# A change to a kernel

A Trainium2 kernel in raw Bass. Each change is traced through the code before it is run; then its result is given, and at the end why.

## The inputs

From the reference program:

~~~python
kernel_name = 'mk_rec_standalone_d1_rec_r8_655b7a'
_drawn_inputs = setup_inputs
def setup_inputs(seed: int=0):
    np.random.seed(seed)
    _w = jnp.asarray
    def _rec_inputs():
        import jax
        import jax.numpy as jnp
        _rk = jax.random.key(seed)
        r_x = jax.random.randint(jax.random.fold_in(_rk, 1), (2048, 24), 0, 1000, jnp.int32)
        return r_x
    r_x = _rec_inputs()
    def _L0_rec_setup():
        import jax, jax.numpy as jnp
        import numpy as np
        FIELD_DIMS = [1000] * 24
        OFFSETS = np.concatenate([[0], np.cumsum(FIELD_DIMS)[:-1]]).astype(np.int64)
        NUM_FIELDS = len(FIELD_DIMS)
        EMBED_DIM = 128
        N_ATT_LAYERS = 3
        N_HEADS = 2
        key = jax.random.key(seed)
        ks = jax.random.split(key, 10)
        B = 2048
        F, E = (NUM_FIELDS, EMBED_DIM)
        D = F * E
        x = jax.random.randint(ks[0], (B, F), 0, 1000, dtype=jnp.int64)
        emb_table = jax.random.normal(ks[1], (sum(FIELD_DIMS), E), jnp.float32) * 0.05
        Wq = jax.random.normal(ks[2], (N_ATT_LAYERS, E, E), jnp.float32) * (1.0 / np.sqrt(E))
        Wk = jax.random.normal(ks[3], (N_ATT_LAYERS, E, E), jnp.float32) * (1.0 / np.sqrt(E))
        Wv = jax.random.normal(ks[4], (N_ATT_LAYERS, E, E), jnp.float32) * (1.0 / np.sqrt(E))
        final_w = jax.random.normal(ks[5], (D, 1), jnp.float32) * 0.0001
        W1 = jax.random.normal(ks[6], (D, 32), jnp.float32) * (1.0 / np.sqrt(D))
        b1 = jnp.zeros((32,), jnp.float32)
        W2 = jax.random.normal(ks[7], (32, 32), jnp.float32) * (1.0 / np.sqrt(32))
        b2 = jnp.zeros((32,), jnp.float32)
        W3 = jax.random.normal(ks[8], (32, 1), jnp.float32) * (1.0 / np.sqrt(32))
        b3 = jnp.zeros((1,), jnp.float32)
        return dict(x=x, emb_table=emb_table, Wq=Wq, Wk=Wk, Wv=Wv, final_w=final_w, W1=W1, b1=b1, W2=W2, b2=b2, W3=W3, b3=b3)
    _L0_rec_all = _L0_rec_setup()
    _L0_rec_in = {k: v for k, v in _L0_rec_all.items() if k in ('emb_table', 'Wq', 'Wk', 'Wv', 'final_w', 'W1', 'b1', 'W2', 'b2', 'W3', 'b3')}
    del _L0_rec_all
    return {'r_x': r_x, 'L0_rec_emb_table': _L0_rec_in['emb_table'], 'L0_rec_Wq': _L0_rec_in['Wq'], 'L0_rec_Wk': _L0_rec_in['Wk'], 'L0_rec_Wv': _L0_rec_in['Wv'], 'L0_rec_final_w': _L0_rec_in['final_w'], 'L0_rec_W1': _L0_rec_in['W1'], 'L0_rec_b1': _L0_rec_in['b1'], 'L0_rec_W2': _L0_rec_in['W2'], 'L0_rec_b2': _L0_rec_in['b2'], 'L0_rec_W3': _L0_rec_in['W3'], 'L0_rec_b3': _L0_rec_in['b3']}
def setup_inputs(seed=0):
    import zlib
    import numpy as np
    out = dict(_drawn_inputs(seed))
    spreads = {'L0_rec_b1': (0.0, 0.8), 'L0_rec_b2': (0.0, 0.8)}
    factors = {'L0_rec_emb_table': 8.0,
     'L0_rec_Wq': 8.0,
     'L0_rec_Wk': 8.0,
     'L0_rec_Wv': 8.0,
     'L0_rec_final_w': 8.0,
     'L0_rec_W1': 8.0,
     'L0_rec_W2': 8.0,
     'L0_rec_W3': 8.0}
    for name, (base, spread) in spreads.items():
        noise = np.random.default_rng([zlib.crc32(name.encode()), seed]).standard_normal(out[name].shape)
        drawn = base * np.exp(spread * noise) if base else spread * noise
        out[name] = jnp.asarray(drawn.astype(out[name].dtype))
    for name, factor in factors.items():
        out[name] = (out[name] * factor).astype(out[name].dtype)
    return out
~~~

## The kernel

This version passes the check below.

~~~python
import concourse.bass as bass
from concourse import mybir
from contextlib import ExitStack
def attention_recommender_kernel(
    nc: bass.Bass,
    x: bass.AP,
    emb_table: bass.AP,
    Wq: bass.AP,
    Wk: bass.AP,
    Wv: bass.AP,
    final_w: bass.AP,
    W1: bass.AP,
    b1: bass.AP,
    W2: bass.AP,
    b2: bass.AP,
    W3: bass.AP,
    b3: bass.AP,
    consts: bass.AP,
    out: bass.AP,
):
    fp32 = mybir.dt.float32
    i32 = mybir.dt.int32
    f32r = mybir.dt.float32r
    ALU = mybir.AluOpType
    ACT = mybir.ActivationFunctionType
    AX = mybir.AxisListType
    B, F = x.shape
    E = emb_table.shape[1]
    L = Wq.shape[0]
    HID = W1.shape[1]
    H = 2
    DH = E // H
    P = 128
    Q = 32
    QB = P // Q
    SB = 16
    T = SB // QB
    NS = 4
    ITB = NS * SB
    NI = B // ITB
    JOBS = L * NS
    LAST = NI - 1
    ROWS = SB * F
    GPS = ROWS // P
    NG = B * F // P
    PREP = JOBS - NS
    DNN0 = 4
    DNN_SLOTS = 3
    FM = F // QB
    CH = 512
    x_rows = x.rearrange("b f -> (b f)").rearrange("(c n p) -> n c p", c=NG // P, p=P)
    w1_v = W1.rearrange("(f e) h -> e f h", f=F)
    fw_v = final_w.rearrange("(f e) o -> f (e o)", f=F)
    ctx = ExitStack()
    with ctx:
        def sb(name, shape, dt=fp32):
            return ctx.enter_context(nc.sbuf_tensor(name, shape, dt))
        def pb(name, shape):
            return ctx.enter_context(nc.psum_tensor(name, shape, fp32))
        def sem(name):
            return ctx.enter_context(nc.semaphore(name))
        cst = sb("cst", [P, P + HID + 3])
        ident = cst[:, 0:P]
        fold = cst[:, P:P + HID]
        field_base = cst[:, P + HID:P + HID + 3]
        wq_sb = sb("wq_sb", [P, L, E])
        wk_sb = sb("wk_sb", [P, L, E])
        wv_sb = sb("wv_sb", [P, L, E])
        wqT = sb("wqT", [P, L, E])
        wkT = sb("wkT", [P, L, E])
        mT_high = sb("mT_high", [P, L, H, E], f32r)
        mT_low = sb("mT_low", [P, L, H, E], f32r)
        w1_sb = sb("w1_sb", [P, F, HID])
        fw_rows = sb("fw_rows", [F, E])
        fwT = sb("fwT", [P, F])
        b1_sb = sb("b1_sb", [P, 1])
        b2_sb = sb("b2_sb", [P, 1])
        b3_sb = sb("b3_sb", [P, 1])
        w2_blocks = sb("w2_blocks", [P, P])
        w3_col = sb("w3_col", [P, 1])
        w3_blocks = sb("w3_blocks", [P, P])
        ones = sb("ones", [P, Q])
        x_int = sb("x_int", [P, NG // P, P], i32)
        x_f = sb("x_f", [P, NG // P, P])
        ids = sb("ids", [P, NG], i32)
        ids_now = sb("ids_now", [P, NS * GPS], i32)
        rows = sb("rows", [P, NS * GPS, E])
        eT = sb("eT", [P, NS, SB, Q])
        attT = sb("attT", [P, NS, SB, Q])
        high = sb("high", [P, 2, ROWS], f32r)
        low = sb("low", [P, 2, ROWS], f32r)
        keys = sb("keys", [P, H, SB, F])
        values = sb("values", [P, 3, T, E])
        centred = sb("centred", [P, 2, T * H, F])
        probs = sb("probs", [P, 2, T * H, Q])
        probsT = sb("probsT", [P, 2, T * H, Q])
        blocks = sb("blocks", [P, 3, T * H, QB, F])
        row_max = sb("row_max", [P, T * H])
        row_sum = sb("row_sum", [P, T * H])
        row_inv = sb("row_inv", [P, T * H])
        weighted = sb("weighted", [P, SB, F])
        att_part = sb("att_part", [P, B])
        h1_part = sb("h1_part", [P, B])
        h1 = sb("h1", [P, CH])
        h2 = sb("h2", [P, CH])
        dnn = sb("dnn", [P, CH])
        logit = sb("logit", [P, CH])
        y = sb("y", [P, CH])
        keys_ps = pb("keys_ps", [P, H, 512])
        values_ps = pb("values_ps", [P, T, E])
        scores_ps = pb("scores_ps", [P, 2, 512])
        out_ps = pb("out_ps", [P, 512])
        turn_ps = pb("turn_ps", [P, 512])
        dnn_ps = pb("dnn_ps", [P, 512])
        loaded = sem("loaded")
        tail_loaded = sem("tail_loaded")
        x_loaded = sem("x_loaded")
        cst_loaded = sem("cst_loaded")
        zeroed = sem("zeroed")
        x_float = sem("x_float")
        x_turned = sem("x_turned")
        ids_ready = sem("ids_ready")
        w_turned = sem("w_turned")
        w_copied = sem("w_copied")
        m_done = sem("m_done")
        m_high = sem("m_high")
        m_copied = sem("m_copied")
        ids_copied = sem("ids_copied")
        high_done = sem("high_done")
        low_done = sem("low_done")
        w3_done = sem("w3_done")
        gathered = [sem(f"gathered{s}") for s in range(NS)]
        rows_turned = sem("rows_turned")
        rows_free = sem("rows_free")
        e_copied = sem("e_copied")
        keys_done = sem("keys_done")
        keys_copied = sem("keys_copied")
        values_done = sem("values_done")
        values_copied = sem("values_copied")
        scores_done = sem("scores_done")
        maxed = sem("maxed")
        centred_done = sem("centred_done")
        exp_done = sem("exp_done")
        summed = sem("summed")
        inverted = sem("inverted")
        normed = sem("normed")
        probs_turned = sem("probs_turned")
        blocks_done = sem("blocks_done")
        out_done = sem("out_done")
        att_done = sem("att_done")
        weighted_done = sem("weighted_done")
        part_done = sem("part_done")
        dnn_done = sem("dnn_done")
        dnn_copied = sem("dnn_copied")
        tail_pe = sem("tail_pe")
        h1_done = sem("h1_done")
        h2_done = sem("h2_done")
        sig_done = sem("sig_done")
        logit_done = sem("logit_done")
        y_done = sem("y_done")
        stored = sem("stored")
        N_ZEROED = 8
        block = ctx.enter_context(nc.Block())
        @block.sync
        def _(sp):
            sp.dma_start(x_int[:], x_rows).then_inc(x_loaded, 16)
            sp.dma_start(cst[:], consts).then_inc(cst_loaded, 16)
            sp.dma_start(wq_sb[:], Wq.rearrange("l e n -> e l n")).then_inc(loaded, 16)
            sp.dma_start(wk_sb[:], Wk.rearrange("l e n -> e l n")).then_inc(loaded, 16)
            sp.dma_start(fw_rows[:], fw_v).then_inc(loaded, 16)
            sp.dma_start(wv_sb[:], Wv.rearrange("l e n -> e l n")).then_inc(loaded, 16)
            sp.dma_start(w1_sb[:], w1_v).then_inc(loaded, 16)
            sp.dma_start(b3_sb[:], b3[None, :].to_broadcast([P, 1])).then_inc(loaded, 16)
            sp.wait_ge(zeroed, N_ZEROED)
            for c in range(P // HID):
                p = slice(c * HID, (c + 1) * HID)
                sp.dma_start(w2_blocks[p, p], W2).then_inc(tail_loaded, 16)
                sp.dma_start(w3_col[p, :], W3).then_inc(tail_loaded, 16)
                sp.dma_start(b1_sb[p, :], b1[:, None]).then_inc(tail_loaded, 16)
                sp.dma_start(b2_sb[p, :], b2[:, None]).then_inc(tail_loaded, 16)
            sp.wait_ge(y_done, 1)
            sp.dma_start(out.rearrange("(c n) o -> c (n o)", n=CH), y[0:P:Q, :]).then_inc(stored, 16)
            sp.wait_ge(stored, 16)
        N_LOADED = 16 * 6
        N_TAIL_LOADED = 16 * 4 * (P // HID)
        @block.gpsimd
        def _(pool):
            def gather_iteration(i, first):
                if not first:
                    pool.wait_ge(gathered[NS - 1], 16 * GPS * i)
                nc.gpsimd.tensor_copy(ids_now[:], ids[:, bass.ds(i * (NS * GPS), NS * GPS)]).then_inc(ids_copied, 1)
                pool.wait_ge(ids_copied, i + 1)
                for s in range(NS):
                    if not first:
                        pool.wait_ge(rows_turned, (i - 1) * NS + s + 1)
                        pool.sem_inc(rows_free, 1)
                    for k in range(GPS):
                        nc.gpsimd.indirect_dma_start(
                            out=rows[:, s * GPS + k, :], out_offset=None, in_=emb_table,
                            in_offset=bass.IndirectOffsetOnAxis(ap=ids_now[:, s * GPS + k:s * GPS + k + 1], axis=0),
                        ).then_inc(gathered[s], 16)
            nc.gpsimd.memset(blocks[:], 0.0).then_inc(zeroed, 1)
            nc.gpsimd.memset(ones[:], 1.0).then_inc(zeroed, 1)
            nc.gpsimd.memset(w2_blocks[:], 0.0).then_inc(zeroed, 1)
            nc.gpsimd.memset(w3_blocks[:], 0.0).then_inc(zeroed, 1)
            pool.wait_ge(ids_ready, 1)
            gather_iteration(0, True)
            pool.wait_ge(ids_ready, NG // P)
            with pool.Fori(1, NI) as i:
                gather_iteration(i, False)
        @block.tensor
        def _(pe):
            def turn_rows(i, s):
                n = i * NS + s
                pe.wait_ge(gathered[s], (i + 1) * (16 * GPS))
                pe.wait_ge(e_copied, n + 1)
                for k in range(GPS):
                    last = nc.tensor.transpose(turn_ps[:, k * P:(k + 1) * P], rows[:, s * GPS + k, :], ident)
                last.then_inc(rows_turned, 1)
            def slot(i, c, first=False, drain=False):
                k = i * JOBS + c
                if not (first and c < 1) and c - 1 < JOBS:
                    b = (c - 1) % JOBS
                    src = eT if b < NS else attT
                    st = b % NS
                    pe.wait_ge(keys_copied, k)
                    if not (first and c < 3):
                        pe.wait_ge(centred_done, k - 2)
                    for m in range(SB):
                        q, t = m % QB, m // QB
                        last = nc.tensor.matmul(
                            scores_ps[q * Q:(q + 1) * Q, b % 2, t * H * F:(t + 1) * H * F].rearrange(
                                "p (h g) -> p h g", h=H),
                            src[:, st, m, :], keys[:, :, m, :], start=True, stop=True)
                    last.then_inc(scores_done, 1)
                if not (first and c < 3):
                    b = (c - 3) % JOBS
                    pe.wait_ge(blocks_done, k - 2)
                    pe.wait_ge(values_copied, k - 2)
                    if not (first and c < 4):
                        pe.wait_ge(att_done, k - 3)
                    for t in range(T):
                        for h in range(H):
                            last = nc.tensor.matmul(
                                out_ps[h * DH:(h + 1) * DH, t * QB * F:(t + 1) * QB * F],
                                values[:, b % 3, t, h * DH:(h + 1) * DH],
                                blocks[:, b % 3, t * H + h, :, :], start=True, stop=True)
                    last.then_inc(out_done, 1)
                if not drain:
                    lay, st = c // NS, c % NS
                    src = eT if lay == 0 else attT
                    pe.wait_ge(low_done, k + 1)
                    for h in range(H):
                        passes = ((mT_high, high), (mT_high, low), (mT_low, high))
                        for n, (m_part, in_part) in enumerate(passes):
                            last = nc.tensor.matmul(keys_ps[:, h, 0:ROWS], m_part[:, lay, h, :], in_part[:, c % 2, :],
                                                    start=(n == 0), stop=(n == len(passes) - 1))
                    last.then_inc(keys_done, 1)
                if not drain:
                    if not (first and c < 1):
                        pe.wait_ge(values_copied, k)
                    if lay == 0:
                        pe.wait_ge(e_copied, i * NS + st + 2)
                    else:
                        pe.wait_ge(att_done, k - NS + 1)
                    for t in range(T):
                        last = nc.tensor.matmul(
                            values_ps[:, t, :], src[:, st, t * QB:(t + 1) * QB, :].rearrange("p b f -> p (b f)"),
                            wv_sb[:, lay, :], start=True, stop=True)
                    last.then_inc(values_done, 1)
                if not drain and DNN0 <= c < DNN0 + DNN_SLOTS:
                    if c == DNN0 and not first:
                        pe.wait_ge(dnn_copied, i)
                    step = FM // DNN_SLOTS
                    for m in range((c - DNN0) * step, (c - DNN0 + 1) * step):
                        for q in range(QB):
                            f = m * QB + q
                            last = nc.tensor.matmul(
                                dnn_ps[q * Q:(q + 1) * Q, 0:ITB], w1_sb[:, f, :],
                                eT[:, :, :, f], start=(m == 0), stop=(m == FM - 1))
                    if c == DNN0 + DNN_SLOTS - 1:
                        last.then_inc(dnn_done, 1)
            pe.wait_ge(cst_loaded, 16)
            for c in range(NG // P):
                pe.wait_ge(x_float, c + 1)
                if c:
                    pe.wait_ge(ids_ready, c)
                nc.tensor.transpose(turn_ps[:, 0:P], x_f[:, c, :], ident).then_inc(x_turned, 1)
            pe.wait_ge(loaded, N_LOADED)
            for lay in range(L):
                if lay:
                    pe.wait_ge(w_copied, lay)
                nc.tensor.transpose(out_ps[:, 0:P], wq_sb[:, lay, :], ident)
                nc.tensor.transpose(out_ps[:, P:2 * P], wk_sb[:, lay, :], ident).then_inc(w_turned, 1)
                pe.wait_ge(w_copied, lay + 1)
                if lay:
                    pe.wait_ge(m_copied, lay)
                for h in range(H):
                    last = nc.tensor.matmul(keys_ps[:, h, 0:E], wkT[h * DH:(h + 1) * DH, lay, :],
                                            wqT[h * DH:(h + 1) * DH, lay, :], start=True, stop=True)
                last.then_inc(m_done, 1)
            pe.wait_ge(ids_ready, NG // P)
            nc.tensor.transpose(turn_ps[:, 0:F], fw_rows[:, :], ident[0:F, 0:F]).then_inc(m_done, 1)
            pe.wait_ge(m_copied, L)
            pe.wait_ge(zeroed, N_ZEROED)
            for s in range(NS):
                turn_rows(0, s)
            for c in range(JOBS):
                slot(0, c, first=True)
                if c >= PREP:
                    turn_rows(1, c - PREP)
            with pe.Fori(1, LAST) as i:
                for c in range(JOBS):
                    slot(i, c)
                    if c >= PREP:
                        turn_rows(i + 1, c - PREP)
            for c in range(JOBS):
                slot(LAST, c)
            for c in range(JOBS, JOBS + 3):
                slot(LAST, c, drain=True)
            pe.wait_ge(dnn_copied, NI)
            pe.wait_ge(part_done, NI * NS)
            pe.wait_ge(tail_loaded, N_TAIL_LOADED)
            pe.wait_ge(w3_done, 1)
            for c in range(B // CH):
                nc.tensor.matmul(keys_ps[c * Q:(c + 1) * Q, 0, :], fold, h1_part[:, c * CH:(c + 1) * CH],
                                 start=True, stop=True).then_inc(tail_pe, 1)
            for c in range(B // CH):
                last = nc.tensor.matmul(out_ps[c * Q:(c + 1) * Q, :], ones[:], att_part[:, c * CH:(c + 1) * CH],
                                        start=True, stop=True)
            pe.wait_ge(h1_done, 1)
            nc.tensor.matmul(keys_ps[:, 1, :], w2_blocks[:], h1[:], start=True, stop=True).then_inc(tail_pe, 1)
            pe.wait_ge(h2_done, 1)
            nc.tensor.matmul(turn_ps[:, :], w3_blocks[:], h2[:], start=True, stop=True).then_inc(tail_pe, 1)
        @block.scalar
        def _(act):
            def copy_rows(i, s, first):
                act.wait_ge(rows_turned, i * NS + s + 1)
                if not first:
                    act.wait_ge(dnn_done, i)
                    act.wait_ge(att_done, (i - 1) * JOBS + s + 1)
                nc.scalar.copy(eT[:, s, :, 0:F],
                               turn_ps[:, 0:ROWS].rearrange("p (b f) -> p b f", b=SB)).then_inc(e_copied, 1)
            def high_part(j, i, c, first=False):
                st = c % NS
                if c % JOBS < NS:
                    src = eT
                    act.wait_ge(e_copied, (i + c // JOBS) * NS + st + 2)
                else:
                    src = attT
                    act.wait_ge(att_done, j - NS + 1)
                if not (first and c < 2):
                    act.wait_ge(keys_done, j - 1)
                nc.scalar.copy(high[:, c % 2, :].rearrange("p (b f) -> p b f", b=SB),
                               src[:, st, :, 0:F]).then_inc(high_done, 1)
            def slot(i, c, first=False, drain=False, last_it=False):
                k = i * JOBS + c
                if not (first and c < 1) and c - 1 < JOBS:
                    b = (c - 1) % JOBS
                    act.wait_ge(values_done, k)
                    if not (first and c < 4):
                        act.wait_ge(out_done, k - 3)
                    nc.scalar.copy(values[:, b % 3, :, :], values_ps[:, :, :]).then_inc(values_copied, 1)
                if not (first and c < 2) and c - 2 < JOBS:
                    b = (c - 2) % JOBS
                    act.wait_ge(probs_turned, k - 1)
                    if not (first and c < 5):
                        act.wait_ge(out_done, k - 4)
                    for q in range(QB):
                        p = slice(q * Q, (q + 1) * Q)
                        last = nc.scalar.copy(blocks[p, b % 3, :, q, :], probsT[p, b % 2, :, 0:F])
                    last.then_inc(blocks_done, 1)
                if not (first and c < 1) and c - 1 < JOBS:
                    b = (c - 1) % JOBS
                    act.wait_ge(centred_done, k)
                    if not (first and c < 3):
                        act.wait_ge(probs_turned, k - 2)
                    nc.scalar.activation(probs[:, b % 2, :, 0:F], centred[:, b % 2, :, :],
                                         ACT.Exp).then_inc(exp_done, 1)
                if not drain and not (c == JOBS - 1 and last_it):
                    high_part(k + 1, i, c + 1, first)
                if not drain:
                    act.wait_ge(keys_done, k + 1)
                    if not (first and c < 1):
                        act.wait_ge(scores_done, k)
                    nc.scalar.copy(keys[:].rearrange("p h b f -> p h (b f)"), keys_ps[:, :, 0:ROWS]).then_inc(keys_copied, 1)
                if not drain and c == DNN0 + DNN_SLOTS:
                    act.wait_ge(dnn_done, i + 1)
                    nc.scalar.copy(h1_part[:, bass.ds(i * ITB, ITB)], dnn_ps[:, 0:ITB]).then_inc(dnn_copied, 1)
            for lay in range(L):
                act.wait_ge(w_turned, lay + 1)
                nc.scalar.copy(wqT[:, lay, :], out_ps[:, 0:P])
                nc.scalar.copy(wkT[:, lay, :], out_ps[:, P:2 * P]).then_inc(w_copied, 1)
                act.wait_ge(m_done, lay + 1)
                nc.scalar.copy(mT_high[:, lay, :, :], keys_ps[:, :, 0:E]).then_inc(m_high, 1)
            act.wait_ge(m_done, L + 1)
            nc.scalar.copy(fwT[:], turn_ps[:, 0:F]).then_inc(e_copied, 1)
            act.wait_ge(zeroed, N_ZEROED)
            for s in range(NS):
                copy_rows(0, s, True)
                if s == 0:
                    high_part(0, 0, 0, first=True)
            for c in range(JOBS):
                slot(0, c, first=True)
                if c >= PREP:
                    copy_rows(1, c - PREP, False)
            with act.Fori(1, LAST) as i:
                for c in range(JOBS):
                    slot(i, c)
                    if c >= PREP:
                        copy_rows(i + 1, c - PREP, False)
            for c in range(JOBS):
                slot(LAST, c, last_it=True)
            for c in range(JOBS, JOBS + 3):
                slot(LAST, c, drain=True)
            act.wait_ge(tail_pe, 4)
            nc.scalar.activation(h1[:], keys_ps[:, 0, :], ACT.Relu, bias=b1_sb[:]).then_inc(h1_done, 1)
            act.wait_ge(tail_pe, 5)
            nc.scalar.activation(h2[:], keys_ps[:, 1, :], ACT.Relu, bias=b2_sb[:]).then_inc(h2_done, 1)
            act.wait_ge(tail_pe, 6)
            nc.scalar.activation(dnn[:], turn_ps[:, :], ACT.Sigmoid, bias=b3_sb[:]).then_inc(sig_done, 1)
            act.wait_ge(logit_done, 1)
            nc.scalar.activation(y[:], logit[:], ACT.Sigmoid).then_inc(y_done, 1)
        @block.vector
        def _(dve):
            def slot(i, c, first=False, drain=False):
                k = i * JOBS + c
                if not (first and c < 2) and c - 2 < JOBS:
                    b = (c - 2) % JOBS
                    dve.wait_ge(normed, k - 1)
                    if not (first and c < 4):
                        dve.wait_ge(blocks_done, k - 3)
                    nc.vector.transpose(probsT[:, b % 2, :, :].rearrange("p a g -> p (a g)"),
                                        probs[:, b % 2, :, :].rearrange("p a g -> p (a g)")).then_inc(probs_turned, 1)
                if not drain:
                    src = eT if c < NS else attT
                    dve.wait_ge(high_done, k + 1)
                    nc.vector.tensor_tensor(low[:, c % 2, :].rearrange("p (b f) -> p b f", b=SB), src[:, c % NS, :, 0:F],
                                            high[:, c % 2, :].rearrange("p (b f) -> p b f", b=SB),
                                            ALU.subtract).then_inc(low_done, 1)
                softmax = not (first and c < 1) and c - 1 < JOBS
                b1_ = (c - 1) % 2
                if softmax:
                    sc = scores_ps[:, b1_, 0:T * H * F].rearrange("p (a g) -> p a g", g=F)
                    dve.wait_ge(scores_done, k)
                    nc.vector.reduce_max(row_max[:], sc, axis=AX.X).then_inc(maxed, 1)
                    dve.wait_ge(maxed, k)
                    if not (first and c < 3):
                        dve.wait_ge(exp_done, k - 2)
                    nc.vector.tensor_tensor(centred[:, b1_, :, :], sc,
                                            row_max[:].unsqueeze(2).to_broadcast([P, T * H, F]),
                                            ALU.subtract).then_inc(centred_done, 1)
                residual = not (first and c < 3)
                lay, st = (c - 3) % JOBS // NS, (c - 3) % NS
                weigh = residual and lay == L - 1
                n = (i if c >= 3 else i - 1) * NS + st
                if residual:
                    dve.wait_ge(out_done, k - 2)
                    nc.vector.tensor_tensor(attT[:, st, :, 0:F],
                                            out_ps[:, 0:ROWS].rearrange("p (b f) -> p b f", b=SB),
                                            (eT if lay == 0 else attT)[:, st, :, 0:F], ALU.add).then_inc(att_done, 1)
                if softmax:
                    dve.wait_ge(exp_done, k)
                    nc.vector.reduce_sum(row_sum[:], probs[:, b1_, :, 0:F], axis=AX.X).then_inc(summed, 1)
                if weigh:
                    dve.wait_ge(att_done, k - 2)
                    nc.vector.tensor_tensor(weighted[:], attT[:, st, :, 0:F],
                                            fwT[:].unsqueeze(1).to_broadcast([P, SB, F]),
                                            ALU.mult).then_inc(weighted_done, 1)
                if softmax:
                    dve.wait_ge(summed, k)
                    nc.vector.reciprocal(row_inv[:], row_sum[:]).then_inc(inverted, 1)
                if weigh:
                    dve.wait_ge(weighted_done, n + 1)
                    nc.vector.reduce_sum(att_part[:, bass.ds(n * SB, SB)], weighted[:], axis=AX.X).then_inc(part_done, 1)
                if softmax:
                    dve.wait_ge(inverted, k)
                    nc.vector.tensor_tensor(probs[:, b1_, :, 0:F], probs[:, b1_, :, 0:F],
                                            row_inv[:].unsqueeze(2).to_broadcast([P, T * H, F]),
                                            ALU.mult).then_inc(normed, 1)
            nc.vector.memset(eT[:], 0.0).then_inc(zeroed, 1)
            nc.vector.memset(attT[:], 0.0).then_inc(zeroed, 1)
            nc.vector.memset(probs[:], 0.0).then_inc(zeroed, 1)
            nc.vector.memset(probsT[:], 0.0).then_inc(zeroed, 1)
            dve.wait_ge(x_loaded, 16)
            for c in range(NG // P):
                nc.vector.tensor_copy(x_f[:, c, :], x_int[:, c, :]).then_inc(x_float, 1)
            dve.wait_ge(cst_loaded, 16)
            for c in range(NG // P):
                dve.wait_ge(x_turned, c + 1)
                for r in range(3):
                    first_col = (r - c * P) % 3
                    last = nc.vector.tensor_scalar(ids[:, c * P + first_col:(c + 1) * P:3],
                                                   turn_ps[:, first_col:P:3],
                                                   field_base[:, r:r + 1], None, ALU.add)
                last.then_inc(ids_ready, 1)
            dve.wait_ge(zeroed, N_ZEROED)
            for lay in range(L):
                dve.wait_ge(m_high, lay + 1)
                nc.vector.tensor_tensor(mT_low[:, lay, :, :], keys_ps[:, :, 0:E], mT_high[:, lay, :, :],
                                        ALU.subtract).then_inc(m_copied, 1)
            dve.wait_ge(e_copied, 1)
            for c in range(JOBS):
                slot(0, c, first=True)
            with dve.Fori(1, LAST) as i:
                for c in range(JOBS):
                    slot(i, c)
            for c in range(JOBS + 3):
                slot(LAST, c, drain=(c >= JOBS))
            dve.wait_ge(tail_loaded, N_TAIL_LOADED)
            for c in range(P // HID):
                p = slice(c * HID, (c + 1) * HID)
                last = nc.vector.tensor_copy(w3_blocks[p, p], w3_col[p, :].to_broadcast([HID, HID]))
            last.then_inc(w3_done, 1)
            dve.wait_ge(sig_done, 1)
            nc.vector.tensor_tensor(logit[:], out_ps[:, :], dnn[:], ALU.add).then_inc(logit_done, 1)
_INS = ['r_x', 'L0_rec_emb_table', 'L0_rec_Wq', 'L0_rec_Wk', 'L0_rec_Wv', 'L0_rec_final_w', 'L0_rec_W1',
        'L0_rec_b1', 'L0_rec_W2', 'L0_rec_b2', 'L0_rec_W3', 'L0_rec_b3']
def _constants(np):
    P, HID, F, DIM = 128, 32, 24, 1000
    ident = np.eye(P, dtype=np.float32)
    fold = np.tile(np.eye(HID, dtype=np.float32), (P // HID, 1))
    p = np.arange(P)
    base = np.stack([((P * n + p) % F) * DIM for n in range(3)], axis=1).astype(np.float32)
    return np.ascontiguousarray(np.concatenate([ident, fold, base], axis=1))
def kernel(**inputs):
    import numpy as _np
    import concourse.bacc as _bacc
    from concourse import mybir as _mybir
    from concourse.bass_utils import run_bass_kernel_spmd as _run
    nc = _bacc.Bacc("TRN2", target_bir_lowering=False, num_devices=1)
    arrays, args = {}, []
    for name in _INS:
        a = _np.ascontiguousarray(inputs[name])
        arrays[f"in_{name}_dram"] = a
        args.append(nc.dram_tensor(f"in_{name}_dram", a.shape, _mybir.dt.from_np(a.dtype), kind="ExternalInput").ap())
    consts = _constants(_np)
    arrays["consts_dram"] = consts
    args.append(nc.dram_tensor("consts_dram", consts.shape, _mybir.dt.float32, kind="ExternalInput").ap())
    args.append(nc.dram_tensor("out_0_dram", (2048, 1), _mybir.dt.float32, kind="ExternalOutput").ap())
    attention_recommender_kernel(nc, *args)
    r = _run(nc, [arrays], core_ids=[0])
    return r.results[0]["out_0_dram"]
~~~

## The check

Each version is built for the chip and then run in the instruction-level simulator with its race detector on. The run must end, and the outputs must be finite and agree with the reference within bounds. A version can fail by a data race, a semaphore race, a deadlock, NaN or inf, wrong values, a read of memory that it has not written, or a refusal by the build. The simulator fills memory that was never written with NaN and refuses most reads of bytes that still belong to an earlier tile. The race detector takes semaphore waits and drains, with what follows from them, as order. Queue order serves between TensorE's matmuls and transposes, except in the row-tile case below; on another engine it does not order a compute instruction's write after an earlier compute instruction's read, whatever the distance. It also counts as data races, when nothing orders them, two engines on one PSUM bank and 32-partition quadrant, reads included; two matmuls from different row tiles of one tiling mode into one bank and quadrant; and two Pool instructions in which different Q7 cores both read or both write the same 16 partitions, the cores being counted from each operand's start partition. A wait on an engine's compute instruction covers its earlier compute instructions. Most reads of SBUF or PSUM bytes last written under another tensor's name are refused, padding included.

## Change 1, to the kernel above

~~~diff
--- before.py
+++ after.py
@@ -159,7 +159,7 @@
         logit_done = sem("logit_done")
         y_done = sem("y_done")
         stored = sem("stored")
-        N_ZEROED = 8
+        N_ZEROED = 7
         block = ctx.enter_context(nc.Block())
         @block.sync
         def _(sp):
@@ -303,10 +303,11 @@
             nc.tensor.transpose(turn_ps[:, 0:F], fw_rows[:, :], ident[0:F, 0:F]).then_inc(m_done, 1)
             pe.wait_ge(m_copied, L)
             pe.wait_ge(zeroed, N_ZEROED)
-            for s in range(NS):
-                turn_rows(0, s)
+            turn_rows(0, 0)
             for c in range(JOBS):
                 slot(0, c, first=True)
+                if c < NS - 1:
+                    turn_rows(0, c + 1)
                 if c >= PREP:
                     turn_rows(1, c - PREP)
             with pe.Fori(1, LAST) as i:
@@ -396,11 +397,11 @@
             act.wait_ge(m_done, L + 1)
             nc.scalar.copy(fwT[:], turn_ps[:, 0:F]).then_inc(e_copied, 1)
             act.wait_ge(zeroed, N_ZEROED)
-            for s in range(NS):
-                copy_rows(0, s, True)
-                if s == 0:
-                    high_part(0, 0, 0, first=True)
+            copy_rows(0, 0, True)
+            high_part(0, 0, 0, first=True)
             for c in range(JOBS):
+                if c < NS - 1:
+                    copy_rows(0, c + 1, True)
                 slot(0, c, first=True)
                 if c >= PREP:
                     copy_rows(1, c - PREP, False)
@@ -452,8 +453,10 @@
                                             ALU.subtract).then_inc(centred_done, 1)
                 residual = not (first and c < 3)
                 lay, st = (c - 3) % JOBS // NS, (c - 3) % NS
-                weigh = residual and lay == L - 1
-                n = (i if c >= 3 else i - 1) * NS + st
+                w = (c + 1) % JOBS
+                weigh = w < 2 * NS and not (first and c < JOBS - 1)
+                ws = w // 2
+                n = (i if c >= JOBS - 1 else i - 1) * NS + ws
                 if residual:
                     dve.wait_ge(out_done, k - 2)
                     nc.vector.tensor_tensor(attT[:, st, :, 0:F],
@@ -462,15 +465,15 @@
                 if softmax:
                     dve.wait_ge(exp_done, k)
                     nc.vector.reduce_sum(row_sum[:], probs[:, b1_, :, 0:F], axis=AX.X).then_inc(summed, 1)
-                if weigh:
-                    dve.wait_ge(att_done, k - 2)
-                    nc.vector.tensor_tensor(weighted[:], attT[:, st, :, 0:F],
+                if weigh and w % 2 == 0:
+                    dve.wait_ge(att_done, (i if c >= JOBS - 1 else i - 1) * JOBS + (L - 1) * NS + ws + 1)
+                    nc.vector.tensor_tensor(weighted[:], attT[:, ws, :, 0:F],
                                             fwT[:].unsqueeze(1).to_broadcast([P, SB, F]),
                                             ALU.mult).then_inc(weighted_done, 1)
                 if softmax:
                     dve.wait_ge(summed, k)
                     nc.vector.reciprocal(row_inv[:], row_sum[:]).then_inc(inverted, 1)
-                if weigh:
+                if weigh and w % 2 == 1:
                     dve.wait_ge(weighted_done, n + 1)
                     nc.vector.reduce_sum(att_part[:, bass.ds(n * SB, SB)], weighted[:], axis=AX.X).then_inc(part_done, 1)
                 if softmax:
@@ -478,10 +481,6 @@
                     nc.vector.tensor_tensor(probs[:, b1_, :, 0:F], probs[:, b1_, :, 0:F],
                                             row_inv[:].unsqueeze(2).to_broadcast([P, T * H, F]),
                                             ALU.mult).then_inc(normed, 1)
-            nc.vector.memset(eT[:], 0.0).then_inc(zeroed, 1)
-            nc.vector.memset(attT[:], 0.0).then_inc(zeroed, 1)
-            nc.vector.memset(probs[:], 0.0).then_inc(zeroed, 1)
-            nc.vector.memset(probsT[:], 0.0).then_inc(zeroed, 1)
             dve.wait_ge(x_loaded, 16)
             for c in range(NG // P):
                 nc.vector.tensor_copy(x_f[:, c, :], x_int[:, c, :]).then_inc(x_float, 1)
@@ -494,6 +493,9 @@
                                                    turn_ps[:, first_col:P:3],
                                                    field_base[:, r:r + 1], None, ALU.add)
                 last.then_inc(ids_ready, 1)
+            nc.vector.memset(eT[:, :, :, F:Q], 0.0).then_inc(zeroed, 1)
+            nc.vector.memset(attT[:, :, :, F:Q], 0.0).then_inc(zeroed, 1)
+            nc.vector.memset(probs[:, :, :, F:Q], 0.0).then_inc(zeroed, 1)
             dve.wait_ge(zeroed, N_ZEROED)
             for lay in range(L):
                 dve.wait_ge(m_high, lay + 1)
@@ -507,6 +509,16 @@
                     slot(i, c)
             for c in range(JOBS + 3):
                 slot(LAST, c, drain=(c >= JOBS))
+            for w in range(JOBS + 3 - (JOBS - 1), 2 * NS):
+                n = LAST * NS + w // 2
+                if w % 2 == 0:
+                    dve.wait_ge(att_done, LAST * JOBS + (L - 1) * NS + w // 2 + 1)
+                    nc.vector.tensor_tensor(weighted[:], attT[:, w // 2, :, 0:F],
+                                            fwT[:].unsqueeze(1).to_broadcast([P, SB, F]),
+                                            ALU.mult).then_inc(weighted_done, 1)
+                else:
+                    dve.wait_ge(weighted_done, n + 1)
+                    nc.vector.reduce_sum(att_part[:, n * SB:(n + 1) * SB], weighted[:], axis=AX.X).then_inc(part_done, 1)
             dve.wait_ge(tail_loaded, N_TAIL_LOADED)
             for c in range(P // HID):
                 p = slice(c * HID, (c + 1) * HID)
~~~

### Trace

1. Hunks in order.
 - `N_ZEROED` goes from 8 to 7 (semaphore `zeroed`).
 - PE prologue: only `turn_rows(0, 0)` precedes the first slots. `turn_rows(0, c + 1)` follows `slot(0, c)` for c = 0, 1, 2 (`turn_ps`, `rows`, `rows_turned`, `e_copied`).
 - ACT prologue: `copy_rows(0, 0)` and `high_part` come first. Then `copy_rows(0, c + 1, True)` stands before `slot(0, c)` for c = 0, 1, 2 (`eT`, `turn_ps`, `e_copied`).
 - DVE slot: the weighting is spread over `w = (c + 1) % JOBS`, multiply on even w and reduce on odd w (`weighted`, `attT`, `att_part`, `weighted_done`, `part_done`).
 - DVE prologue: four whole memsets are removed. Three memsets of columns `F:Q` are added after the ids. `probsT` has none.
 - DVE tail: a loop finishes the remaining w values.

2. Constants: F=24, Q=32, JOBS=12, NS=4, L=3, NI=32, LAST=31, ROWS=384, GPS=3, PREP=8.

3. `zeroed` count. Pool increments it for `blocks`, `ones`, `w2_blocks` and `w3_blocks`, which is 4; DVE now adds 3. The total of 7 equals the new constant, and every wait asks for the full total, so no subset of increments can meet it. Closed.

4. Is `probsT` read unwritten? The DVE transpose writes `probsT[:, b % 2, :, :]`, all 32 columns of that half. ACT reads `probsT[p, b % 2, :, 0:F]` after `act.wait_ge(probs_turned, k - 1)`. The transpose input includes `probs` columns 24:32, which the new memset covers and `dve.wait_ge(zeroed, N_ZEROED)` orders. Closed.

5. Padding of `eT` and `attT`. The scores matmul takes `src[:, st, m, :]` with 32 columns. Columns 24:32 come from the memsets, columns 0:24 from ACT copies or the residual. PE passes `pe.wait_ge(zeroed, N_ZEROED)` before any slot. Closed.

6. Could the later memsets starve the ids? The id path needs `x_loaded`, `cst_loaded`, `x_float` and `x_turned`, and none of these waits on `zeroed`. SP issues its main loads before its `zeroed` wait. Closed.

7. Prologue by hand, first slot. `e_copied` is 1 from the `fwT` copy.
 - PE `turn_rows(0, 0)` waits `gathered[0]` >= 48 and `e_copied` >= 1, giving `rows_turned` 1.
 - ACT `copy_rows(0, 0)` gives `e_copied` 2, and `high_part(0, 0, 0)` waits for 2 and gives `high_done` 1.
 - DVE `slot(0, 0)` gives `low_done` 1.
 - PE `slot(0, 0)` has no scores. Its keys wait `low_done` >= 1; its values wait `e_copied` >= 0+0+2 = 2. `keys_done` 1 and `values_done` 1 follow. The wait on `values_copied` is skipped because `first and c < 1`.
 - PE `turn_rows(0, 1)` waits `e_copied` >= 2 and gives `rows_turned` 2.

8. ACT loop, c=0. `copy_rows(0, 1, True)` waits `rows_turned` >= 2, which is met, and gives `e_copied` 3. In `slot(0, 0)`, the values copy, the blocks and the exp are skipped (c < 1 or c < 2). `high_part(1, 0, 1, first)` waits `e_copied` >= 3 and gives `high_done` 2. The keys copy waits `keys_done` >= 1 and gives `keys_copied` 1. `values_copied` stays at 0.

9. ACT loop, c=1. The first call is `copy_rows(0, 2, True)`, whose first line is `act.wait_ge(rows_turned, i * NS + s + 1)`, that is `rows_turned` >= 3. Only `turn_rows(0, 2)` supplies that, and PE calls it after all of `slot(0, 1)`. Does PE's `slot(0, 1)` need anything from ACT's `slot(0, 1)`?

10. PE `slot(0, 1)`, k=1. Scores wait `keys_copied` >= 1: met. The output part is skipped (c < 3). Keys wait `low_done` >= 2, which DVE reaches in its `slot(0, 1)` from `high_done` 2, ahead of its scores wait. `keys_done` becomes 2.
 Then the values part runs `if not (first and c < 1): pe.wait_ge(values_copied, k)`, which is `values_copied` >= 1.
 The only increment is ACT's `nc.scalar.copy(values[:, b % 3, :, :], values_ps[:, :, :]).then_inc(values_copied, 1)`. Its first execution is in ACT `slot(0, 1)`, behind `copy_rows(0, 2)`.

11. The cycle is closed. PE in `slot(0, 1)` waits for `values_copied` 1. ACT, stopped in `copy_rows(0, 2)`, waits for `rows_turned` 3. PE emits the third turn only after the slot in which it is stopped. Each engine's waits stand in its own instruction stream, so neither can pass its wait. No other engine increments either semaphore. The hang happens on every schedule.

12. Does a fault come earlier? `turn_ps` is rewritten by `turn_rows(0, 1)` only after `e_copied` 2. `keys_ps` is first rewritten after `m_copied` reaches L, which follows both readers. Pool's second iteration passes its `gathered[3]` wait, then `rows_turned` 1 and 2, refills `rows` sets already turned, and stops at 3. Nothing fails before the cycle.

13. Spread weighting, steady state. The multiply for w=0 is at c=11, after the residual of job 8 in the same slot; `att_done` >= 12i+9 matches. The multiply for w=6 at c=5 reads `attT[:, 3]`, which is overwritten at c=6. The `summed` and `inverted` waits follow that multiply in c=5: `inverted` is on the reciprocal issued after it, and a wait on an engine's compute instruction covers its earlier compute instructions. Closed. The indices give n from 0 to 127 in total, 128 increments.

14. Tail loop. Slot c=14 has w=3, a reduce that reads `weighted`. The tail starts at w = 15-11 = 4 with a multiply that writes `weighted`, after waiting `att_done` >= 372+8+2+1 = 383. That comes from slot c=13, before the c=14 reduce, and nothing waits on `part_done` there. This write after a read has no order, and w=6 after the w=5 reduce likewise. It is a data race, but it sits at the end of a run that stops in iteration 0.

15. Ranking: the PE/ACT cycle at slot 1 is certain and met first. The tail race on `weighted` would need the run to reach its end. The forecast is a deadlock.

Verdict before the run: it deadlocks (chance of passing: 2 in 100).

### Result

The version deadlocked.

~~~text
DeadlockException: Deadlock detected!
simulate(): machine quiescent with 20 timeline(s) still parked — deadlock:
  core 0 I-177: parked on SemWait { wait: SyncWait { sync_type: semaphore, id: 121, ant_name: Some("rows_turned"), wait_mode: sem_ge_reg, wait_value: None, wait_reg: Some("Pool_tmp_174") }, receive_overhead_ns: 8 }
  core 0 I-1991: parked on SemWait { wait: SyncWait { sync_type: semaphore, id: 121, ant_name: Some("rows_turned"), wait_mode: sem_ge_imm, wait_value: Some(3), wait_reg: None }, receive_overhead_ns: 8 }
  core 0 I-2777: parked on SemWait { wait: SyncWait { sync_type: semaphore, id: 131, ant_name: Some("exp_done"), wait_mode: sem_ge_imm, wait_value: Some(1), wait_reg: None }, receive_overhead_ns: 7 }
[cut]
~~~

## Trying a fix

Steps 10 and 11 found this fault. I-1991, parked on `rows_turned` for 3, fits ACT in `copy_rows(0, 2, True)`. The repair must issue each turn before the PE slot that needs ACT's next values copy. The tail race of step 14 is mended too.

~~~diff
--- before.py
+++ after.py
@@ -306,7 +306,7 @@
             turn_rows(0, 0)
             for c in range(JOBS):
-                slot(0, c, first=True)
                 if c < NS - 1:
                     turn_rows(0, c + 1)
+                slot(0, c, first=True)
                 if c >= PREP:
                     turn_rows(1, c - PREP)
@@ -513,4 +513,5 @@
                 n = LAST * NS + w // 2
                 if w % 2 == 0:
+                    dve.wait_ge(part_done, n)
                     dve.wait_ge(att_done, LAST * JOBS + (L - 1) * NS + w // 2 + 1)
                     nc.vector.tensor_tensor(weighted[:], attT[:, w // 2, :, 0:F],
~~~

Turn c + 1 now needs only `e_copied` c + 2, which ACT supplies before its slot c, so `rows_turned` 3 arrives before PE waits for `values_copied` 1. In the tail, `part_done` reaches 126 and 127 through the reduces already issued, so those waits order each rewrite of `weighted` and cannot hang. The main risk is a fault in the spread weighting or the narrower memsets that the early stop hid; the index and wait counts agree on paper. Chance of passing: 88 in 100.

The patched version passed the check.

The run confirms the cure: the cycle is gone and nothing behind it fails the check; the patched version was not run on a chip. Both hunks were run together, so neither is proven alone. The added tail wait orders only the two rewrites of `weighted`. Given up is part of the early start: TensorE's `slot(0, 0)` now stands behind the second gather and turn. The try says that turn c + 1 "needs only" `e_copied` c + 2; it also waits for `gathered[c + 1]`, which Pool's first iteration supplies without waiting for any slot. The order could also be mended in ScalarE's stream (not run), with the row copy placed inside the slot, after the values copy and before `high_part`. Moving `copy_rows` behind the whole slot would hang, because `high_part` in `slot(0, 0)` waits for `e_copied` 3.

## Why change 1 failed

Each engine's waits stand in its own stream, so an increment that comes after a blocked wait on the same engine cannot help to release it. The rule comes from the code. Before the change, all four turns and copies preceded the first slot on both engines.

A chip would hang as well (not run).

For the tail, the check's rule decides: VectorE's queue does not order a write after an earlier read. In the steady slots the `normed` wait of the next slot covers the reduce.

The trace in hindsight. Step 11 decided it, with steps 9 and 10 supplying the counts; these three hold. Step 12 is wrong on `keys_ps`: it says the bank is "first rewritten after `m_copied` reaches L", but the layer loop already rewrites it for layers 1 and 2, each time after `pe.wait_ge(m_copied, lay)`. Its conclusion stands.

The parked wait for `exp_done` 1 fits step 10, since VectorE had got past the scores of its `slot(0, 1)`.

Step 14's second fault recounts: the tail starts at w = 4, and `att_done` 383 comes from slot 13, before the w = 3 reduce in slot 14. No run reached it unmended. The patched version lacks it: `dve.wait_ge(part_done, n)` asks 126 and then 127, the counts left by the w = 3 and w = 5 reduces.

To carry over. When a prologue is interleaved with the first pipeline slots on two engines, list each engine's waits in program order for the first two or three slots. Check that what each wait needs is issued on the other engine ahead of any wait there for something that this engine issues only after its own wait.
